# A change to a kernel

A Trainium2 kernel in raw Bass. Each change is traced through the code before it is run; then its result is given, and at the end why.

## The inputs

From the reference program:

~~~python
kernel_name = 'mk_adaln_ffn_d1_seqx_r8_534d3f'
~~~

The reference program's inputs, by name, type and shape:

~~~text
x: float32 [128, 32, 512]
cond_512: float32 [128, 64]
L0_cond_weights: float32 [4, 32, 32, 3]
L0_cond_biases: float32 [4, 32]
L0_cond_mod_w: float32 [4, 32, 64]
L0_cond_mod_b: float32 [4, 32]
L0_ffn_gate_w: float32 [16, 512]
L0_ffn_bias: float32 [16]
L0_ffn_Wg: float32 [16, 256, 512]
L0_ffn_Wu: float32 [16, 256, 512]
L0_ffn_Wd: float32 [16, 512, 256]
L0_ffn_Sg: float32 [256, 512]
L0_ffn_Su: float32 [256, 512]
L0_ffn_Sd: float32 [512, 256]
~~~

## The kernel

This version passes the check below. Parts that the changes do not touch are left out, as marked.

~~~python
from contextlib import ExitStack
import concourse.bass as bass
from concourse import mybir
P = 128
F32 = mybir.dt.float32
F32R = mybir.dt.float32r
BF16 = mybir.dt.bfloat16
I32 = mybir.dt.int32
U32 = mybir.dt.uint32
ALU = mybir.AluOpType
ACT = mybir.ActivationFunctionType
AX_X = mybir.AxisListType.X
def mk_adaln_ffn(nc, x, styleT, cw, cb, modT, mod_b, gateT, ebias, Wup, Wdn, Sup, Sdn, out):
    B, C, L = x.shape
    NL, _, _, K = cw.shape
    SD = styleT.shape[0]
    E, _, HC, I2 = Wup.shape
    I, H = I2 // 2, HC * P
    TOPK = 4
    T = B * C
    G = T // P
    NB = P // C
    IC = I // P
    JOB = 2 * P
    MAXJOBS = T // JOB
    assert 2 * MAXJOBS == T // P
    COLS = T // P
    PAD = 2 * P
    TAPS = (3, 6, 3, 6)
    TAP0 = (0, 3, 9, 12)
    NT = sum(TAPS)
    UP, SAME, DOWN, SQ = K, K + 1, K + 3, K + 6
    NM = K + 6
    Q = P // C
    W = 2 * L // Q
    SCALE = 1.0 / float(C * K * K) ** 0.5
    assert L == 512 and H == L and C * NB == P and 2 * I == 512 and NL == 4 and K == 3
    JOBS = TOPK * T // JOB + E
    BK = (1 / 8, 3 / 8, 3 / 8, 1 / 8)
    UPK = tuple(2 * b for b in BK)
    x_rows = x.rearrange("b c l -> (b c) l")
    h_rows = nc.dram_tensor("h_rows", [T + PAD, H], F32, kind="Internal").ap()
    lists = nc.dram_tensor("lists", [P * E * COLS, 2], F32, kind="Internal").ap()
    with ExitStack() as ctx:
        def sb(name, shape, dt=F32):
            return ctx.enter_context(nc.sbuf_tensor(name, shape, dt))
        def sem(name):
            return ctx.enter_context(nc.semaphore(name))
        bank = [ctx.enter_context(nc.psum_tensor(f"bank{i}", [P, 512], F32)) for i in range(8)]
# ... lines 50 to 85 left out
        wup = [[sb(f"wup{b}_{x}", [P, HC, 2 * I], F32R) for x in ("hi", "lo")] for b in range(2)]
        wdn = [[sb(f"wdn{b}_{x}", [P, IC, H], F32R) for x in ("hi", "lo")] for b in range(2)]
# ... lines 88 to 100 left out
        xt = [sb("xt_hi", [P, 2, HC, P], F32R), sb("xt_lo", [P, 2, HC, P], F32R)]
        sg = sb("sg", [P, 2, I])
        z = sb("z", [P, 2, I])
        zt = [sb("zt_hi", [P, 2, IC, P], F32R), sb("zt_lo", [P, 2, IC, P], F32R)]
# ... lines 105 to 111 left out
        tsum = sb("tsum", [P, 1])
# ... lines 113 to 128 left out
        before = sb("before", [P, E + 1, E])
        iota_b = sb("iota_b", [P, E + 1], I32)
        iota_bf = sb("iota_bf", [P, E + 1])
        spread = sb("spread", [P, 4, E + 1, E])
        job0 = sb("job0", [P, E + 1])
        rank = sb("rank", [P, E + 1])
        found = sb("found", [P, E + 1, E])
        order = sb("order", [P, E + 1])
        first = sb("first", [P, E + 1])
        beyond = sb("beyond", [P, E + 1])
        table = sb("table", [P, E + 1, 5], I32)
        ahalf = sb("ahalf", [P, E // 2])
        pairs = sb("pairs", [P, 1])
        meta = sb("meta", [P, 3], I32)
        all_ids = sb("all_ids", [P, E * COLS], I32)
        gid = sb("gid", [P, 2, 1], I32)
        sid = sb("sid", [P, 2, 1], I32)
        sid_next = sb("sid_next", [P, 2, 1], I32)
        xg = sb("xg", [P, 2, H])
        yb = sb("yb", [P, 2, H])
        names = ("style_loaded taps_loaded bias_loaded gate_loaded iota_done consts_done dve_step taps_ready mats_ready wsqt_ready "
                 "s_psum diag_t wts_hi wts_lo dem_psum sqrt_done s_ready scales_ready "
                 "raw_loaded w_hi w_lo fill_written "
                 "x_loaded0 x_loaded1 base_loaded0 base_loaded1 x0_hi x0_lo "
                 "l0_done l1_done l2_done l3_done t1_ready t2_ready t3_ready h_ready "
                 "x1_ready x1_stacked x2_ready x3_ready xt_t xt_hi xt_lo up_done sg_ready z_ready "
                 "logits_done sig_ready mask_ready prefix_done place_ready zt_t zt_hi zt_lo down_done "
                 "o_ready h_written0 h_written1 o_written0 o_written1 scattered0 scattered1 "
                 "lists_loaded count_done table_ready ids_ready logit_ready "
                 "gather_id b_gathered0 b_gathered1 b_xt_t b_xt_hi b_xt_lo b_up b_sg b_z b_zt_t b_zt_hi b_zt_lo "
                 "b_down b_y scatter_id b_added0 b_added1 landed_pool landed_act landed_dve landed_pe landed_sp").split()
        S = {n: sem(n) for n in names}
        LANDS = {nc.gpsimd.engine: "pool", nc.scalar.engine: "act", nc.vector.engine: "dve", nc.tensor.engine: "pe"}
        def land(eng):
            eng.sem_inc(S[f"landed_{LANDS[eng.engine]}"], 1)
        def hi_passes(pe, dst, terms):
            for n, (lhs, rhs, data_moves) in enumerate(terms):
                for a in range(2):
                    r = pe.matmul(dst, lhs[a if data_moves else 0], rhs[0 if data_moves else a],
                                  start=n == 0 and a == 0, stop=False)
            return r
        def lo_passes(pe, dst, terms, last=True):
            for n, (lhs, rhs, data_moves) in enumerate(terms):
                r = pe.matmul(dst, lhs[0 if data_moves else 1], rhs[1 if data_moves else 0],
                              start=False, stop=last and n == len(terms) - 1)
            return r
        def in_lists(value, least, most):
            return nc.s_assert_within(value, least, most, skip_runtime_bounds_check_because=
                                      "an expert has at most MAXJOBS jobs, so its columns are its own in the lists")
        def routed(eng, first_job, other_jobs):
            eng.wait_ge(S["table_ready"], 1)
            turns = eng.value_load(meta[0:1, 0:1], min_val=1, max_val=E // 2)
            experts = eng.value_load(meta[0:1, 1:2], min_val=1, max_val=E)
            with eng.Fori(0, turns) as p:
                first = eng.value_load(table[0:1, bass.ds(p * 2, 1), 2], min_val=0, max_val=JOBS)
                for u in range(2):
                    i = p * 2 + u
                    def one():
                        at = first_job(i, first, 1 - u)
                        end = eng.value_load(table[0:1, bass.ds(i, 1), 3], min_val=1, max_val=JOBS)
                        with eng.If(first + 1 < end):
                            other_jobs(first, end, at, 1 - u)
                        land(eng)
                        return end
                    if u == 0:
                        first = one()
# ... lines 195 to 197 left out
        MATRICES = ((0, 0, K), (1, SAME, 2), (2, DOWN, 3), (None, UP, 1))
# ... lines 199 to 212 left out
        def of_matrices(src, at, m):
            return big[:, at:at + m].rearrange("p t q c -> p (t q c)") if src is None else bank[src][:, 0:m * P]
        block = ctx.enter_context(nc.Block())
        @block.sync
        def _(sp):
# ... lines 218 to 233 left out
            def stack(g):
                sp.wait_ge(S["x1_ready"], g * 2 + 2)
                if not (isinstance(g, int) and g == 0):
                    sp.wait_ge(S["l1_done"], g * 2)
                for q, (plane, src, dst) in enumerate(((1, 0, 1), (0, 0, 0), (1, 0, 0), (0, 1, 0))):
                    n = W - src - dst
                    for b in range(NB):
                        sp.dma_start(x1[C * q:C * q + C, :, b, dst:dst + n].bitcast(F32),
                                     x1p[C * b:C * b + C, :, plane, src:src + n].bitcast(F32)).then_inc(S["x1_stacked"], 16)
# ... lines 243 to 245 left out
            sp.dma_start(xraw[:, 0, :], x_rows[P * 2:P * 3, :]).then_inc(S["x_loaded0"], 16)
            def body(g, par, k, head=False, tail=0):
                if tail < 2:
                    if tail < 1 or g < G - 1:
# ... lines 250 to 264 left out
            def load_expert(number):
                sp.dma_start(wraw[:], Wup[bass.ds(number, 1)].rearrange("a p c i -> p (a c) i")).then_inc(S["raw_loaded"], 16)
                sp.dma_start(wdraw[:], Wdn[bass.ds(number, 1)].rearrange("a p c h -> p (a c) h")).then_inc(S["raw_loaded"], 16)
            body(0, 0, 0, head=True)
            body(1, 1, None)
            body(2, 0, None)
            sp.wait_ge(S["w_lo"], HC + IC)
            load_expert(0)
            with sp.Fori(1, (G - 4) // 2) as it:
# ... lines 274 to 285 left out
            with sp.Fori(0, experts) as i:
                sp.wait_ge(S["w_lo"], (i + 2) * (HC + IC))
                load_expert(sp.value_load(table[0:1, bass.ds(i + 1, 1), 0], min_val=0, max_val=E - 1))
            sp.wait_ge(S["raw_loaded"], (experts + 2) * 32)
            sp.sem_inc(S["landed_sp"], 1)
        @block.gpsimd
        def _(pool):
# ... lines 293 to 308 left out
            def scatter(g, par):
                pool.wait_ge(S["place_ready"], g + 1)
                land(pool)
                for k in range(TOPK):
                    pool.indirect_dma_start(
                        out=lists, out_offset=bass.IndirectOffsetOnAxis(ap=place[:, par, k:k + 1], axis=0),
                        in_=entry[:, par, k, :], in_offset=None).then_inc(S[f"scattered{par}"], 16)
# ... lines 316 to 322 left out
            def column(i):
                return pool.value_load(table[0:1, bass.ds(i, 1), 1], min_val=0, max_val=(E - 1) * COLS)
            def gather(u):
                pool.indirect_dma_start(out=xg[:, u, :], out_offset=None, in_=h_rows,
                                        in_offset=bass.IndirectOffsetOnAxis(ap=gid[:, u, :], axis=0)).then_inc(S[f"b_gathered{u}"], 16)
            for u in range(2):
                pool.tensor_copy(gid[:, u, :], all_ids[:, u:u + 1]).then_inc(S["gather_id"], 1)
            pool.wait_ge(S["gather_id"], 2)
            for u in range(2):
                gather(u)
            pool.wait_ge(S["o_written0"], 16 * (G // 2))
            pool.wait_ge(S["o_written1"], 16 * (G // 2))
            def add(u):
                pool.indirect_dma_start(out=out, out_offset=bass.IndirectOffsetOnAxis(ap=sid[:, u, :], axis=0),
                                        in_=yb[:, u, :], in_offset=None, compute_op=ALU.add).then_inc(S[f"b_added{u}"], 16)
            def add_last(j):
                pool.wait_ge(S["b_added0"], 16 * (j + 1))
                pool.wait_ge(S["b_added1"], 16 * (j + 1))
                pool.wait_ge(S["scatter_id"], j * 4 + 2)
                land(pool)
                for u in range(2):
                    pool.tensor_copy(sid[:, u, :], sid_next[:, u, :]).then_inc(S["scatter_id"], 1)
                for u in range(2):
                    pool.wait_ge(S["scatter_id"], j * 4 + 4)
                    pool.wait_ge(S["b_y"], j * 2 + (1 + u))
                    land(pool)
                    add(u)
            def job(j, here, ahead):
                for u in range(2):
                    pool.wait_ge(S[f"b_gathered{u}"], 16 * (j + 1))
                    land(pool)
                    pool.tensor_copy(gid[:, u, :], all_ids[:, bass.ds(ahead + u, 1)]).then_inc(S["gather_id"], 1)
                for u in range(2):
                    pool.wait_ge(S["gather_id"], j * 2 + (3 + u))
                    pool.wait_ge(S["b_xt_t"], j * 2 + (1 + u))
                    land(pool)
                    gather(u)
                add_last(j)
                for u in range(2):
                    pool.tensor_copy(sid_next[:, u, :], all_ids[:, bass.ds(here + u, 1)]).then_inc(S["scatter_id"], 1)
# ... lines 363 to 377 left out
            pool.wait_ge(S["b_added1"], 16 * (jobs + 2))
            pool.wait_ge(S["b_gathered0"], 16 * (jobs + 1))
            pool.wait_ge(S["b_gathered1"], 16 * (jobs + 1))
        @block.scalar
        def _(act):
            def weights_hi(n, b, c):
                dst = wup[b][0][:, c, :] if c < HC else wdn[b][0][:, c - HC, :]
                raw = wraw[:, c, :] if c < HC else wdraw[:, c - HC, :]
                if c == 0:
                    act.wait_ge(S["raw_loaded"], n * 32 + 32)
                act.activation(dst, raw, ACT.Copy).then_inc(S["w_hi"], 1)
            for q in range(Q):
                act.dma_start(modb[C * q:C * q + C, :], mod_b.rearrange("l c -> c l"), allow_slow_non_contiguous=True).then_inc(S["bias_loaded"], 16)
                act.dma_start(cbias[C * q:C * q + C, :], cb.rearrange("l c -> c l"), allow_slow_non_contiguous=True).then_inc(S["bias_loaded"], 16)
            act.dma_start(biasrow[:], ebias.rearrange("(a e) -> a e", a=1).broadcast_to([P, E])).then_inc(S["bias_loaded"], 16)
            act.wait_ge(S["taps_ready"], 1)
            matrices(act, range(Q // 2, Q), lambda dst, src: act.activation(dst, src, ACT.Copy)).then_inc(S["mats_ready"], 1)
            for n, (src, at, m) in enumerate(MATRICES):
                act.wait_ge(S["diag_t"], n + 1) if src is not None else act.wait_ge(S["mats_ready"], 2)
                act.activation(cwt[0][:, at:at + m, :].rearrange("p t m -> p (t m)"), of_matrices(src, at, m),
                               ACT.Copy).then_inc(S["wts_hi"], 1)
            def first_in(g, par, k):
                act.wait_ge(S[f"x_loaded{par}"], 16 * (k + 1))
                land(act)
                act.activation(x0[0][:, 1:L + 1], xraw[:, par, :], ACT.Copy, scale=own[:, 0, bass.ds(g, 1)]).then_inc(S["x0_hi"], 1)
            def evac(g, samples, src, dst, l, done):
                for n, b in enumerate(samples):
                    r = act.activation(dst[:, n], src[:, n], ACT.Identity, scale=cA[:, l, bass.ds(g * NB + b, 1)],
                                       bias=cB[:, l, bass.ds(g * NB + b, 1)])
                r.then_inc(done, 1)
            def layer0(g):
                act.wait_ge(S["l0_done"], g + 1)
                if not (isinstance(g, int) and g == 0):
                    act.wait_ge(S["x1_ready"], g * 2)
                land(act)
                act.activation(t1[:], bank[0][:].rearrange("p (w two) -> p two w", two=2), ACT.Identity,
                               scale=own[:, 1, bass.ds(g, 1)], bias=own[:, 2, bass.ds(g, 1)]).then_inc(S["t1_ready"], 1)
            def body(g, par, k, tail=0):
                early = isinstance(g, int)
                stage = not (early and g == 0)
                if stage:
                    act.wait_ge(S["xt_t"], g)
                    act.activation(xt[0][:, 0].rearrange("p q (b c) -> p q b c", b=NB),
                                   bank[5][:].rearrange("p (b q c) -> p q b c", b=NB, q=Q), ACT.Copy).then_inc(S["xt_hi"], 1)
                if tail < 1:
                    layer0(g + 1)
# ... lines 424 to 434 left out
                if stage:
                    act.wait_ge(S["up_done"], g)
                    if not (early and g == 1):
                        act.wait_ge(S["z_ready"], g - 1)
                    act.activation(sg[:, 0, :], bank[6][:, 0:I], ACT.Sigmoid).then_inc(S["sg_ready"], 1)
                for ph in range(2):
                    if ph == 1 and stage:
                        act.wait_ge(S["zt_t"], g)
                        act.activation(zt[0][:, 0].rearrange("p c t -> p (c t)"), bank[7][:, 0:I], ACT.Copy).then_inc(S["zt_hi"], 1)
                    if tail < 2:
                        act.wait_ge(S["l2_done"], g * 2 + (ph + 1))
# ... lines 446 to 450 left out
                if stage:
                    act.wait_ge(S["logit_ready"], g)
                    if not (early and g == 1):
                        act.wait_ge(S["mask_ready"], g - 1)
                    act.activation(sig[:], logit[:], ACT.Sigmoid).then_inc(S["sig_ready"], 1)
                if tail < 2:
                    act.wait_ge(S["l3_done"], g + 1)
                    if not (early and g < 2):
                        act.wait_ge(S[f"h_written{par}"], k[0] * (16 * Q))
                        act.wait_ge(S["xt_t"], g - 1)
# ... lines 461 to 466 left out
                           scale=SCALE * SCALE, bias=epsb[:]).then_inc(S["sqrt_done"], 1)
            act.wait_ge(S["gate_loaded"], 16)
            act.activation(gwt[:, :, 0, :], gnat[:], ACT.Copy).then_inc(S["wts_hi"], 1)
            act.wait_ge(S["scales_ready"], 1)
            layer0(0)
            first_in(1, 1, 0)
            for c in range(HC + IC):
                weights_hi(0, 0, c)
            act.wait_ge(S["scales_ready"], 2)
            for g in range(3):
                body(g, g % 2, (g // 2, (g + 1) // 2))
            with act.Fori(0, (G - 6) // 2) as it:
                body(it * 2 + 3, 1, (it + 1, it + 2))
                body(it * 2 + 4, 0, (it + 2, it + 2))
            for g in range(G - 3, G + 1):
                body(g, g % 2, (g // 2, (g + 1) // 2), tail=max(0, g - G + 2))
            for c in range(HC + IC):
                weights_hi(1, 1, c)
            def turned_in(j, u):
                act.wait_ge(S["b_xt_t"], j * 2 + (u + 1))
                act.activation(xt[0][:, u].rearrange("p c t -> p (c t)"), bank[4 + u][:], ACT.Copy).then_inc(S["b_xt_hi"], 1)
            for u in range(2):
                turned_in(0, u)
            def job(j, ahead, b):
                def w(*chunks):
                    for c in chunks if ahead is not None else ():
                        weights_hi(ahead, 1 - b, c)
                def gate(u):
                    act.wait_ge(S["b_up"], j * 2 + (u + 1))
                    act.activation(sg[:, u, :], bank[u][:, 0:I], ACT.Sigmoid).then_inc(S["b_sg"], 1)
                def z_in(u):
                    act.wait_ge(S["b_zt_t"], j * 2 + (u + 1))
                    act.activation(zt[0][:, u].rearrange("p c t -> p (c t)"), bank[2 + u][:, 0:I], ACT.Copy).then_inc(S["b_zt_hi"], 1)
                gate(0)
                w(0)
                z_in(0)
                w(1)
                gate(1)
                turned_in(j + 1, 0)
                w(2)
                z_in(1)
                w(3)
                turned_in(j + 1, 1)
                w(4, 5)
            def first_job(i, first, b):
                job(first, i + 2, b)
            def other_jobs(first, end, at, b):
                with act.Fori(first + 1, end) as j:
                    job(j, None, b)
            routed(act, first_job, other_jobs)
        @block.vector
        def _(dve):
            count = [0]
            def link(ins):
                ins.then_inc(S["dve_step"], 1)
                count[0] += 1
                dve.wait_ge(S["dve_step"], count[0])
            flat = lambda a: a.rearrange("p l i k -> p (l i) k")
            dve.memset(zrow[:], 0.0)
            dve.memset(epsb[:], 1e-8)
            dve.memset(big[:].rearrange("p t b c -> p (t b c)"), 0.0)
            for a in range(2):
                dve.memset(x0[a][:, 0:L + 2:L + 1].bitcast(F32), 0.0)
                dve.memset(x1[:, a, :, 0:W:W - 1].bitcast(F32), 0.0)
                dve.memset(x2[a][:, :, W:W + 2].bitcast(F32), 0.0)
                dve.memset(x3[a][:, 1, :, 0:1].bitcast(F32), 0.0)
            link(dve.memset(cum[:].rearrange("p a e -> p (a e)"), 0.0))
            dve.wait_ge(S["iota_done"], 9)
            link(dve.memset(all_lists[:].rearrange("p n w -> p (n w)"), 0.0))
            dve.tensor_copy(all_lists[:, :, 0].rearrange("p (n a) -> p n a", a=2),
                            pad_i[:].rearrange("p (n a) -> p n a", n=1).broadcast_to([P, E * COLS // 2, 2]))
            link(dve.tensor_copy(iota_e[:], iota_ei[:]))
            dve.tensor_copy(tok[:], tok_i[:])
            dve.tensor_scalar(region[:], iota_e[:], float(T), None, ALU.mult)
            link(dve.tensor_scalar(thresh[:], iota_e[:], float(JOB), None, ALU.mult))
            link(dve.tensor_copy(iota_bf[:], iota_b[:]))
            dve.tensor_tensor(before[:], iota_bf[:].rearrange("p (i a) -> p i a", a=1).broadcast_to([P, E + 1, E]),
                              iota_e[:].rearrange("p (a e) -> p a e", a=1).broadcast_to([P, E + 1, E]), ALU.is_gt)
            dve.memset(tsum[:], 0.0).then_inc(S["consts_done"], 1)
            def owns(n, a):
                for b in range(NB):
                    rows = slice(C * b, C * b + C)
                    r = dve.tensor_copy(own[rows, n, :], a[rows, 0, :].rearrange("p (g b) -> p g b", b=NB)[:, :, b])
                return r
            dve.wait_ge(S["taps_loaded"], 16 * Q)
            for l in (0, 2):
# ... lines 553 to 572 left out
            link(ins)
            dve.memset(tsum[:], 0.0).then_inc(S["taps_ready"], 1)
            matrices(dve, range(Q // 2), dve.tensor_copy).then_inc(S["mats_ready"], 1)
            dve.wait_ge(S["s_psum"], 1)
# ... lines 577 to 583 left out
            for n, (src, at, m) in enumerate(MATRICES):
                dve.wait_ge(S["wts_hi"], n + 1)
                dve.tensor_tensor(cwt[1][:, at:at + m, :].rearrange("p t m -> p (t m)"), of_matrices(src, at, m),
                                  cwt[0][:, at:at + m, :].rearrange("p t m -> p (t m)").bitcast(F32), ALU.subtract).then_inc(S["wts_lo"], 1)
            def first_in(g, par, k):
                dve.wait_ge(S["x0_hi"], g + 1)
                dve.scalar_tensor_tensor(out=x0[1][:, 1:L + 1], in0=xraw[:, par, :], scalar=own[:, 0, bass.ds(g, 1)],
                                         in1=x0[0][:, 1:L + 1].bitcast(F32), op0=ALU.mult, op1=ALU.subtract).then_inc(S["x0_lo"], 1)
            first_in(0, 0, None)
            dve.wait_ge(S["sqrt_done"], 1)
            def inverse(l):
                return dve.reciprocal(d[:, l:l + 2].rearrange("p l g -> p (l g)"), dv[:, l:l + 2].rearrange("p l g -> p (l g)"))
# ... lines 596 to 608 left out
            link(dve.tensor_scalar(edge[:], s[:, 2, :], cbias[:, 1:2], -UPK[0], ALU.mult, ALU.mult))
            dve.memset(tsum[:], 0.0).then_inc(S["scales_ready"], 1)
            dve.wait_ge(S["wts_hi"], len(MATRICES) + 1)
            dve.tensor_tensor(gwt[:, :, 1, :], gnat[:], gwt[:, :, 0, :].bitcast(F32), ALU.subtract).then_inc(S["wts_lo"], 1)
            def weights_lo(n, b, c):
                dst = wup[b][1][:, c, :] if c < HC else wdn[b][1][:, c - HC, :]
                hi = wup[b][0][:, c, :] if c < HC else wdn[b][0][:, c - HC, :]
                raw = wraw[:, c, :] if c < HC else wdraw[:, c - HC, :]
                dve.wait_ge(S["w_hi"], n * (HC + IC) + (c + 1))
                dve.tensor_tensor(dst, raw, hi.bitcast(F32), ALU.subtract).then_inc(S["w_lo"], 1)
            base = [count[0], 0, None]
            def step(ins):
                base[1] += 1
                ins.then_inc(S["dve_step"], 1)
                dve.wait_ge(S["dve_step"], base[0] + base[1] if base[2] is None else base[2] + base[1])
            def minus(lo, src, hi):
                return dve.tensor_tensor(lo, src, hi.bitcast(F32), ALU.subtract)
            def layer0(g):
                dve.wait_ge(S["t1_ready"], g + 1)
                if not (isinstance(g, int) and g == 0):
                    dve.wait_ge(S["x1_stacked"], g * (16 * Q * NB))
                dve.tensor_copy(x1p[:, 0], t1[:]).then_inc(S["x1_ready"], 1)
                dve.wait_ge(S["x1_ready"], g * 2 + 1)
                minus(x1p[:, 1], t1[:], x1p[:, 0]).then_inc(S["x1_ready"], 1)
            def body(g, par, k, tail=0):
                early = isinstance(g, int)
# ... lines 635 to 646 left out
                if stage:
                    dve.wait_ge(S["xt_hi"], g)
                    turned = lambda a: a[:, 0].rearrange("p q (b c) -> p q b c", b=NB)
                    dve.tensor_tensor(turned(xt[1]), bank[5][:].rearrange("p (b q c) -> p q b c", b=NB, q=Q),
                                      turned(xt[0]).bitcast(F32), ALU.subtract).then_inc(S["xt_lo"], 1)
                if tail < 1:
                    layer0(g + 1)
                if tail < 2:
                    for ph in range(2):
# ... lines 656 to 662 left out
                        dve.wait_ge(S["x2_ready"], g * 4 + (2 * ph + 1))
                        minus(x2[1][:, two, 0:W], t2[:, two, :], x2[0][:, two, 0:W]).then_inc(S["x2_ready"], 1)
                if stage:
                    dve.wait_ge(S["sg_ready"], g)
                    step(dve.tensor_tensor(z[:, 0, :], sg[:, 0, :], bank[6][:, 0:I], ALU.mult))
                    dve.tensor_tensor(z[:, 0, :], z[:, 0, :], bank[6][:, I:2 * I], ALU.mult).then_inc(S["z_ready"], 1)
                for ph in range(2):
                    if ph == 1 and stage:
                        dve.wait_ge(S["zt_hi"], g)
                        dve.tensor_tensor(zt[1][:, 0].rearrange("p c t -> p (c t)"), bank[7][:, 0:I],
                                          zt[0][:, 0].rearrange("p c t -> p (c t)").bitcast(F32), ALU.subtract).then_inc(S["zt_lo"], 1)
                    if tail < 2:
                        two = slice(2 * ph, 2 * ph + 2)
# ... lines 676 to 689 left out
                        if ph == 1:
                            minus(x3[1][half, 1, :, 0], t3f[half], x3[0][half, 1, :, 0])
                        minus(planes[1], turned, planes[0]).then_inc(S["x3_ready"], 1)
                if stage:
                    dve.wait_ge(S["logits_done"], g)
# ... lines 695 to 753 left out
            dve.tensor_scalar(beyond[:], iota_bf[:], rank[:, E:E + 1], job0[:, E:E + 1], ALU.is_ge, ALU.mult)
            dve.tensor_scalar(ahalf[:], iota_e[:, 0:E // 2], 2.0, rank[:, E:E + 1], ALU.mult, ALU.is_lt)
            link(dve.tensor_tensor(found[:], found[:], rows(some), ALU.mult))
            dve.reduce_sum(pairs[:], ahalf[:], AX_X)
            dve.tensor_tensor(spread[:, 2], found[:], rows(iota_e[:]), ALU.mult)
            link(dve.tensor_tensor(spread[:, 3], found[:], rows(job0[:, 0:E]), ALU.mult))
            dve.reduce_sum(order[:], spread[:, 2], AX_X)
            link(dve.reduce_sum(first[:], spread[:, 3], AX_X))
            dve.tensor_copy(meta[:, 0:1], pairs[:])
            dve.tensor_copy(meta[:, 1:2], rank[:, E:E + 1])
            dve.tensor_copy(meta[:, 2:3], job0[:, E:E + 1])
            dve.tensor_copy(table[:, :, 0], order[:])
            dve.tensor_scalar(table[:, :, 1], order[:], float(COLS), None, ALU.mult)
            link(dve.tensor_tensor(first[:], first[:], beyond[:], ALU.add))
            dve.tensor_copy(table[:, :, 2], first[:])
            dve.tensor_scalar(table[:, 0:E, 4], first[:, 1:E + 1], 1.0, None, ALU.subtract)
            dve.tensor_copy(table[:, 0:E, 3], first[:, 1:E + 1]).then_inc(S["table_ready"], 1)
            for c in range(3):
                weights_lo(1, 1, c)
            dve.wait_ge(S["lists_loaded"], 16)
            dve.tensor_copy(all_ids[:], all_lists[:, :, 0]).then_inc(S["ids_ready"], 1)
            for c in range(3, HC + IC):
                weights_lo(1, 1, c)
            def turned_in(j, u):
                dve.wait_ge(S["b_xt_hi"], j * 2 + (u + 1))
                dve.tensor_tensor(xt[1][:, u].rearrange("p c t -> p (c t)"), bank[4 + u][:],
                                  xt[0][:, u].rearrange("p c t -> p (c t)").bitcast(F32), ALU.subtract).then_inc(S["b_xt_lo"], 1)
            dve.memset(tsum[:], 0.0).then_inc(S["b_zt_lo"], 2)
            dve.memset(yb[:].rearrange("p u h -> p (u h)"), 0.0).then_inc(S["b_y"], 2)
            for u in range(2):
                turned_in(0, u)
            def job(j, ahead, b, at):
                def w(*chunks):
                    for c in chunks if ahead is not None else ():
                        weights_lo(ahead, 1 - b, c)
                def glu(u):
                    dve.wait_ge(S["b_sg"], j * 2 + (u + 1))
                    dve.tensor_tensor(z[:, u, :], sg[:, u, :], bank[u][:, 0:I], ALU.mult).then_inc(S["dve_step"], 1)
                    dve.wait_ge(S["dve_step"], j * 2 + (count[0] + u + 1))
                    dve.tensor_tensor(z[:, u, :], z[:, u, :], bank[u][:, I:2 * I], ALU.mult).then_inc(S["b_z"], 1)
                def z_in(u):
                    dve.wait_ge(S["b_zt_hi"], j * 2 + (u + 1))
                    dve.tensor_tensor(zt[1][:, u].rearrange("p c t -> p (c t)"), bank[2 + u][:, 0:I],
                                      zt[0][:, u].rearrange("p c t -> p (c t)").bitcast(F32), ALU.subtract).then_inc(S["b_zt_lo"], 1)
                def weighted(u):
                    dve.wait_ge(S["b_down"], j * 2 + (u + 1))
                    dve.wait_ge(S[f"b_added{u}"], 16 * (j + 2))
                    dve.tensor_scalar(yb[:, u, :], bank[6 + u][:], all_lists[:, bass.ds(at + u, 1), 1], None,
                                      ALU.mult).then_inc(S["b_y"], 1)
                glu(0)
                w(0)
                z_in(0)
                w(1)
                glu(1)
                turned_in(j + 1, 0)
                w(2)
                z_in(1)
                w(3)
                weighted(0)
                turned_in(j + 1, 1)
                weighted(1)
                w(4, 5)
            def first_job(i, first, b):
                at = dve.value_load(table[0:1, bass.ds(i, 1), 1], min_val=0, max_val=(E - 1) * COLS)
                job(first, i + 2, b, at)
                return at
            def other_jobs(first, end, at, b):
                with dve.Fori(first + 1, end) as j:
                    job(j, None, b, in_lists((j - first) * 2 + at, 0, E * COLS - 2))
            routed(dve, first_job, other_jobs)
        @block.tensor
        def _(pe):
            pe.wait_ge(S["style_loaded"], 32)
            for l in range(NL):
                r = pe.matmul(bank[4][:, l * B:(l + 1) * B], modwt[:, l].rearrange("d a c -> d (a c)"), styt[:], start=True, stop=True)
            r.then_inc(S["s_psum"], 1)
            pe.wait_ge(S["iota_done"], 9)
            pe.wait_ge(S["mats_ready"], 2)
            for dst, at, n in [m for m in MATRICES if m[0] is not None] + [(5, SQ, 4)]:
                for t in range(n):
                    r = pe.transpose(bank[dst][:, P * t:P * t + P], big[:, at + t].rearrange("p q c -> p (q c)"), ident[:])
                r.then_inc(S["diag_t"], 1)
            pe.wait_ge(S["wsqt_ready"], 1)
            for l in range(NL):
                r = pe.matmul(bank[4][:, l * B:(l + 1) * B], wsqt[:, l, :], s2[:, l, :], start=True, stop=True)
            r.then_inc(S["dem_psum"], 1)
            def up(u, b):
                return [([x[:, u, c, :] for x in xt], [w[:, c, :] for w in wup[b]], False) for c in range(HC)]
            def down(u, b):
                return [([x[:, u, c, :] for x in zt], [w[:, c, :] for w in wdn[b]], False) for c in range(IC)]
            def turn_z(u, dst):
                for c in range(IC):
                    r = pe.transpose(dst[:, P * c:P * c + P], z[:, u, P * c:P * c + P], ident[:])
                return r
            def layer0(g):
                if isinstance(g, int) and g == 0:
                    pe.wait_ge(S["wts_lo"], len(MATRICES))
                else:
                    pe.wait_ge(S["t1_ready"], g)
                same = [([w[:, k, :] for w in cwt], [x[:, k:k + L] for x in x0], True) for k in range(K)]
                pe.wait_ge(S["x0_hi"], g + 1)
                hi_passes(pe, bank[0][:], same)
                pe.wait_ge(S["x0_lo"], g + 1)
                lo_passes(pe, bank[0][:], same).then_inc(S["l0_done"], 1)
            def columns(m, rows, data):
                return [w[0:rows, m, :] for w in cwt], [data(a) for a in range(2)], True
            def body(g, par, tail=0):
# ... lines 861 to 866 left out
                if not (early and g < 2):
                    pe.wait_ge(S["mask_ready"], g - 1)
                    pe.wait_ge(S["zt_lo"], g - 1)
                    pe.matmul(bank[7][:, 0:E], tri[:], mask[:], start=True, stop=False)
                    pe.matmul(bank[7][:, 0:E], ones[:], cum[:, par, :], start=False, stop=True).then_inc(S["prefix_done"], 1)
                if stage:
                    pe.wait_ge(S["h_ready"], g)
# ... lines 874 to 878 left out
                if tail < 2:
# ... lines 880 to 885 left out
                    for ph in range(2):
# ... lines 887 to 890 left out
                        hi_passes(pe, dst, terms)
                        lo_passes(pe, dst, terms).then_inc(S["l1_done"], 1)
                if stage:
                    if early and g == 1:
                        pe.wait_ge(S["w_lo"], HC + IC)
                    else:
                        pe.wait_ge(S["z_ready"], g - 1)
                    pe.wait_ge(S["xt_hi"], g)
                    hi_passes(pe, bank[6][:], up(0, 0))
                    pe.wait_ge(S["xt_lo"], g)
                    lo_passes(pe, bank[6][:], up(0, 0)).then_inc(S["up_done"], 1)
                if tail < 2:
                    if stage:
                        pe.wait_ge(S["t3_ready"], g * 2)
                    for ph in range(2):
# ... lines 906 to 915 left out
                        if ph == 1:
                            lo_passes(pe, bank[1][:, 0:NB], first)
                        lo_passes(pe, dst, terms).then_inc(S["l2_done"], 1)
                if stage:
                    pe.wait_ge(S["z_ready"], g)
                    if not (early and g == 1):
                        pe.wait_ge(S["place_ready"], g - 1)
                    turn_z(0, bank[7]).then_inc(S["zt_t"], 1)
                if stage:
                    if tail < 1:
# ... lines 926 to 935 left out
                    pe.wait_ge(S["zt_hi"], g)
                    hi_passes(pe, bank[5][:], down(0, 0))
                    pe.wait_ge(S["zt_lo"], g)
                    lo_passes(pe, bank[5][:], down(0, 0)).then_inc(S["down_done"], 1)
                if tail < 2:
                    pe.wait_ge(S["t2_ready"], g * 2 + 1)
                    dst = bank[1][:].rearrange("p (b w) -> p b w", b=NB)
                    terms = [columns(DOWN, P, lambda a: x3[a][:, 1, :, 0:W // 2]),
                             columns(DOWN + 1, P, lambda a: x3[a][:, 0, :, 1:W // 2 + 1]),
                             columns(DOWN + 2, P, lambda a: x3[a][:, 1, :, 1:W // 2 + 1])]
                    pe.wait_ge(S["x3_ready"], g * 4 + 3)
                    hi_passes(pe, dst, terms)
                    pe.wait_ge(S["x3_ready"], g * 4 + 4)
                    lo_passes(pe, dst, terms).then_inc(S["l3_done"], 1)
            layer0(0)
            for g in range(3):
                body(g, g % 2)
            with pe.Fori(0, (G - 6) // 2) as it:
                body(it * 2 + 3, 1)
                body(it * 2 + 4, 0)
            body(G - 3, 1)
            body(G - 2, 0)
            body(G - 1, 1, tail=1)
            body(G, 0, tail=2)
            body(G + 1, 1, tail=3)
            pe.wait_ge(S["place_ready"], G)
            pe.matmul(bank[7][:, 0:E], ones[:], cum[:, G % 2, :], start=True, stop=True).then_inc(S["count_done"], 1)
            def turn_in(j, u):
                pe.wait_ge(S[f"b_gathered{u}"], 16 * (j + 1))
                if isinstance(j, int):
                    pe.wait_ge(S["o_ready"], G)
                else:
                    pe.wait_ge(S["b_xt_lo"], j * 2 + (u - 1))
                for c in range(HC):
                    r = pe.transpose(bank[4 + u][:, P * c:P * c + P], xg[:, u, P * c:P * c + P], ident[:])
                r.then_inc(S["b_xt_t"], 1)
            pe.wait_ge(S["w_lo"], 2 * (HC + IC))
            for u in range(2):
                turn_in(0, u)
            def job(j, ahead, b):
                pe.wait_ge(S["b_zt_lo"], j * 2 + 2)
                if ahead is not None:
                    pe.wait_ge(S["w_lo"], ahead * (HC + IC))
                pe.wait_ge(S["b_xt_hi"], j * 2 + 1)
                hi_passes(pe, bank[0][:], up(0, b))
                pe.wait_ge(S["b_xt_lo"], j * 2 + 1)
                lo_passes(pe, bank[0][:], up(0, b)).then_inc(S["b_up"], 1)
                pe.wait_ge(S["b_y"], j * 2 + 2)
                pe.wait_ge(S["b_xt_hi"], j * 2 + 2)
                hi_passes(pe, bank[1][:], up(1, b))
                pe.wait_ge(S["b_z"], j * 2 + 1)
                turn_z(0, bank[2]).then_inc(S["b_zt_t"], 1)
                pe.wait_ge(S["b_xt_lo"], j * 2 + 2)
                lo_passes(pe, bank[1][:], up(1, b)).then_inc(S["b_up"], 1)
                turn_in(j + 1, 0)
                pe.wait_ge(S["b_zt_hi"], j * 2 + 1)
                hi_passes(pe, bank[6][:], down(0, b))
                pe.wait_ge(S["b_zt_lo"], j * 2 + 3)
                lo_passes(pe, bank[6][:], down(0, b)[:1], last=False)
                pe.wait_ge(S["b_z"], j * 2 + 2)
                turn_z(1, bank[3]).then_inc(S["b_zt_t"], 1)
                turn_in(j + 1, 1)
                lo_passes(pe, bank[6][:], down(0, b)[1:]).then_inc(S["b_down"], 1)
                pe.wait_ge(S["b_zt_hi"], j * 2 + 2)
                hi_passes(pe, bank[7][:], down(1, b))
                pe.wait_ge(S["b_zt_lo"], j * 2 + 4)
                lo_passes(pe, bank[7][:], down(1, b)).then_inc(S["b_down"], 1)
            def first_job(i, first, b):
                job(first, i + 2, b)
            def other_jobs(first, end, at, b):
                with pe.Fori(first + 1, end) as j:
                    job(j, None, b)
            routed(pe, first_job, other_jobs)
def _laid_out(inputs):
    import numpy as np
    x, style, mod_w, gate = (inputs[n] for n in ("x", "cond_512", "L0_cond_mod_w", "L0_ffn_gate_w"))
    Wg, Wu, Wd, Sg, Su, Sd = (inputs[f"L0_ffn_{n}"] for n in ("Wg", "Wu", "Wd", "Sg", "Su", "Sd"))
    NB = P // x.shape[1]
    E, I, H = Wg.shape
    up = lambda g, u: np.concatenate([g, u], -2).swapaxes(-1, -2).reshape(*g.shape[:-2], P, H // P, 2 * I)
    down = lambda d: d.swapaxes(-1, -2).reshape(*d.shape[:-2], I // P, P, H).swapaxes(-2, -3)
    modT = mod_w.transpose(2, 0, 1)[:, :, None, :]
    return {
        "x": x,
        "styleT": style.T,
        "cw": inputs["L0_cond_weights"],
        "cb": inputs["L0_cond_biases"],
        "modT": np.broadcast_to(modT, (*modT.shape[:2], NB, modT.shape[3])),
        "mod_b": inputs["L0_cond_mod_b"],
        "gateT": gate.T.reshape(P, H // P, E),
        "ebias": inputs["L0_ffn_bias"],
        "Wup": up(Wg, Wu),
        "Wdn": down(Wd),
        "Sup": up(Sg, Su),
        "Sdn": down(Sd),
    }
def kernel(**inputs):
# ... lines 1033 to 1035 left out
    from concourse.bass_utils import run_bass_kernel_spmd as _run
    nc = _bacc.Bacc("TRN2", target_bir_lowering=False, num_devices=1)
    arrays, args = {}, []
    for name, laid in _laid_out({n: _np.asarray(a) for n, a in inputs.items()}).items():
        a = _np.ascontiguousarray(laid)
        arrays[f"in_{name}"] = a
        args.append(nc.dram_tensor(f"in_{name}", a.shape, _mybir.dt.from_np(a.dtype), kind="ExternalInput").ap())
    B, C, L = inputs["x"].shape
    out = nc.dram_tensor("out_rows", [B * C + 256, L], _mybir.dt.float32, kind="ExternalOutput").ap()
# ... lines 1045 to 1048 left out
~~~

## The check

Each version is built for the chip and then run in the instruction-level simulator with its race detector on. The run must end, and the outputs must be finite and agree with the reference within bounds. A version can fail by a data race, a semaphore race, a deadlock, NaN or inf, wrong values, a read of memory that it has not written, or a refusal by the build. The simulator fills memory that was never written with NaN and refuses most reads of bytes that still belong to an earlier tile. The race detector takes semaphore waits and drains, with what follows from them, as order. Queue order serves between TensorE's matmuls and transposes, except in the row-tile case below; on another engine it does not order a compute instruction's write after an earlier compute instruction's read, whatever the distance. It also counts as data races, when nothing orders them, two engines on one PSUM bank and 32-partition quadrant, reads included; two matmuls from different row tiles of one tiling mode into one bank and quadrant; and two Pool instructions in which different Q7 cores both read or both write the same 16 partitions, the cores being counted from each operand's start partition. A wait on an engine's compute instruction covers its earlier compute instructions. Most reads of SBUF or PSUM bytes last written under another tensor's name are refused, padding included.

## Change 1, to the kernel above

~~~diff
--- before.py
+++ after.py
@@ -155,7 +155,7 @@
                  "logits_done sig_ready mask_ready prefix_done place_ready zt_t zt_hi zt_lo down_done "
                  "o_ready h_written0 h_written1 o_written0 o_written1 scattered0 scattered1 "
                  "lists_loaded count_done table_ready ids_ready logit_ready "
-                 "gather_id b_gathered0 b_gathered1 b_xt_t b_xt_hi b_xt_lo b_up b_sg b_z b_zt_t b_zt_hi b_zt_lo "
+                 "gather_id b_gathered0 b_gathered1 b_xt_t b_xt_hi b_xt_lo b_gate b_up b_sg b_z b_zt_hi b_zt_lo "
                  "b_down b_y scatter_id b_added0 b_added1 landed_pool landed_act landed_dve landed_pe landed_sp").split()
         S = {n: sem(n) for n in names}
         LANDS = {nc.gpsimd.engine: "pool", nc.scalar.engine: "act", nc.vector.engine: "dve", nc.tensor.engine: "pe"}
@@ -491,23 +491,22 @@
                 def w(*chunks):
                     for c in chunks if ahead is not None else ():
                         weights_hi(ahead, 1 - b, c)
-                def gate(u):
-                    act.wait_ge(S["b_up"], j * 2 + (u + 1))
-                    act.activation(sg[:, u, :], bank[u][:, 0:I], ACT.Sigmoid).then_inc(S["b_sg"], 1)
-                def z_in(u):
-                    act.wait_ge(S["b_zt_t"], j * 2 + (u + 1))
-                    act.activation(zt[0][:, u].rearrange("p c t -> p (c t)"), bank[2 + u][:, 0:I], ACT.Copy).then_inc(S["b_zt_hi"], 1)
+                def gate(c):
+                    act.wait_ge(S["b_gate"], j * 2 + (c + 1))
+                    act.activation(sg[:, c, :], bank[0][:, JOB * c:JOB * c + JOB], ACT.Sigmoid).then_inc(S["b_sg"], 1)
+                def z_in(c):
+                    act.wait_ge(S["b_z"], j * 2 + (c + 1))
+                    act.activation(zt[0][:, :, c, :], z[:, c, :].rearrange("p (u t) -> p u t", u=2), ACT.Copy).then_inc(S["b_zt_hi"], 1)
                 gate(0)
                 w(0)
                 z_in(0)
                 w(1)
                 gate(1)
-                turned_in(j + 1, 0)
                 w(2)
                 z_in(1)
-                w(3)
-                turned_in(j + 1, 1)
-                w(4, 5)
+                for u in range(2):
+                    turned_in(j + 1, u)
+                w(3, 4, 5)
             def first_job(i, first, b):
                 job(first, i + 2, b)
             def other_jobs(first, end, at, b):
@@ -778,7 +777,6 @@
                 dve.wait_ge(S["b_xt_hi"], j * 2 + (u + 1))
                 dve.tensor_tensor(xt[1][:, u].rearrange("p c t -> p (c t)"), bank[4 + u][:],
                                   xt[0][:, u].rearrange("p c t -> p (c t)").bitcast(F32), ALU.subtract).then_inc(S["b_xt_lo"], 1)
-            dve.memset(tsum[:], 0.0).then_inc(S["b_zt_lo"], 2)
             dve.memset(yb[:].rearrange("p u h -> p (u h)"), 0.0).then_inc(S["b_y"], 2)
             for u in range(2):
                 turned_in(0, u)
@@ -786,15 +784,15 @@
                 def w(*chunks):
                     for c in chunks if ahead is not None else ():
                         weights_lo(ahead, 1 - b, c)
-                def glu(u):
-                    dve.wait_ge(S["b_sg"], j * 2 + (u + 1))
-                    dve.tensor_tensor(z[:, u, :], sg[:, u, :], bank[u][:, 0:I], ALU.mult).then_inc(S["dve_step"], 1)
-                    dve.wait_ge(S["dve_step"], j * 2 + (count[0] + u + 1))
-                    dve.tensor_tensor(z[:, u, :], z[:, u, :], bank[u][:, I:2 * I], ALU.mult).then_inc(S["b_z"], 1)
-                def z_in(u):
-                    dve.wait_ge(S["b_zt_hi"], j * 2 + (u + 1))
-                    dve.tensor_tensor(zt[1][:, u].rearrange("p c t -> p (c t)"), bank[2 + u][:, 0:I],
-                                      zt[0][:, u].rearrange("p c t -> p (c t)").bitcast(F32), ALU.subtract).then_inc(S["b_zt_lo"], 1)
+                def glu(c):
+                    dve.wait_ge(S["b_sg"], j * 2 + (c + 1))
+                    dve.tensor_tensor(z[:, c, :], sg[:, c, :], bank[0][:, JOB * c:JOB * c + JOB], ALU.mult).then_inc(S["dve_step"], 1)
+                    dve.wait_ge(S["b_up"], j * 2 + (c + 1))
+                    dve.wait_ge(S["dve_step"], j * 2 + (count[0] + c + 1))
+                    dve.tensor_tensor(z[:, c, :], z[:, c, :], bank[1][:, JOB * c:JOB * c + JOB], ALU.mult).then_inc(S["b_z"], 1)
+                def z_in(c):
+                    dve.wait_ge(S["b_zt_hi"], j * 2 + (c + 1))
+                    minus(zt[1][:, :, c, :], z[:, c, :].rearrange("p (u t) -> p u t", u=2), zt[0][:, :, c, :]).then_inc(S["b_zt_lo"], 1)
                 def weighted(u):
                     dve.wait_ge(S["b_down"], j * 2 + (u + 1))
                     dve.wait_ge(S[f"b_added{u}"], 16 * (j + 2))
@@ -805,14 +803,12 @@
                 z_in(0)
                 w(1)
                 glu(1)
-                turned_in(j + 1, 0)
-                w(2)
                 z_in(1)
-                w(3)
+                for u in range(2):
+                    turned_in(j + 1, u)
                 weighted(0)
-                turned_in(j + 1, 1)
                 weighted(1)
-                w(4, 5)
+                w(2, 3, 4, 5)
             def first_job(i, first, b):
                 at = dve.value_load(table[0:1, bass.ds(i, 1), 1], min_val=0, max_val=(E - 1) * COLS)
                 job(first, i + 2, b, at)
@@ -973,33 +969,37 @@
             for u in range(2):
                 turn_in(0, u)
             def job(j, ahead, b):
-                pe.wait_ge(S["b_zt_lo"], j * 2 + 2)
+                tokens = [x.rearrange("p u c t -> p c u t") for x in xt]
+                def up_turned(col):
+                    return [([w[:, c, col:col + P] for w in wup[b]], [x[:, c] for x in tokens], True) for c in range(HC)]
                 if ahead is not None:
                     pe.wait_ge(S["w_lo"], ahead * (HC + IC))
-                pe.wait_ge(S["b_xt_hi"], j * 2 + 1)
-                hi_passes(pe, bank[0][:], up(0, b))
-                pe.wait_ge(S["b_xt_lo"], j * 2 + 1)
-                lo_passes(pe, bank[0][:], up(0, b)).then_inc(S["b_up"], 1)
-                pe.wait_ge(S["b_y"], j * 2 + 2)
                 pe.wait_ge(S["b_xt_hi"], j * 2 + 2)
-                hi_passes(pe, bank[1][:], up(1, b))
-                pe.wait_ge(S["b_z"], j * 2 + 1)
-                turn_z(0, bank[2]).then_inc(S["b_zt_t"], 1)
-                pe.wait_ge(S["b_xt_lo"], j * 2 + 2)
-                lo_passes(pe, bank[1][:], up(1, b)).then_inc(S["b_up"], 1)
-                turn_in(j + 1, 0)
-                pe.wait_ge(S["b_zt_hi"], j * 2 + 1)
-                hi_passes(pe, bank[6][:], down(0, b))
-                pe.wait_ge(S["b_zt_lo"], j * 2 + 3)
-                lo_passes(pe, bank[6][:], down(0, b)[:1], last=False)
-                pe.wait_ge(S["b_z"], j * 2 + 2)
-                turn_z(1, bank[3]).then_inc(S["b_zt_t"], 1)
-                turn_in(j + 1, 1)
-                lo_passes(pe, bank[6][:], down(0, b)[1:]).then_inc(S["b_down"], 1)
-                pe.wait_ge(S["b_zt_hi"], j * 2 + 2)
-                hi_passes(pe, bank[7][:], down(1, b))
-                pe.wait_ge(S["b_zt_lo"], j * 2 + 4)
-                lo_passes(pe, bank[7][:], down(1, b)).then_inc(S["b_down"], 1)
+                for c in range(IC):
+                    for n, done in enumerate(("b_gate", "b_up")):
+                        dst = bank[n][:, JOB * c:JOB * c + JOB].rearrange("p (u t) -> p u t", u=2)
+                        terms = up_turned(I * n + P * c)
+                        for k, (lhs, rhs, _) in enumerate(terms):
+                            for a in range(2):
+                                pe.matmul(dst, lhs[a], rhs[0], start=k == 0 and a == 0, stop=False)
+                        if c == 0 and n == 0:
+                            pe.wait_ge(S["b_xt_lo"], j * 2 + 2)
+                        for k, (lhs, rhs, _) in enumerate(terms):
+                            r = pe.matmul(dst, lhs[0], rhs[1], start=False, stop=k == HC - 1)
+                        r.then_inc(S[done], 1)
+                for u in range(2):
+                    turn_in(j + 1, u)
+                for c in range(IC):
+                    for u in range(2):
+                        if c == 0:
+                            pe.wait_ge(S["b_y"], j * 2 + (u + 1))
+                        pe.wait_ge(S["b_zt_hi"], j * 2 + (c + 1))
+                        for a in range(2):
+                            pe.matmul(bank[6 + u][:], zt[0][:, u, c, :], wdn[b][a][:, c, :], start=c == 0 and a == 0, stop=False)
+                        pe.wait_ge(S["b_zt_lo"], j * 2 + (c + 1))
+                        r = pe.matmul(bank[6 + u][:], zt[1][:, u, c, :], wdn[b][0][:, c, :], start=False, stop=c == IC - 1)
+                        if c == IC - 1:
+                            r.then_inc(S["b_down"], 1)
             def first_job(i, first, b):
                 job(first, i + 2, b)
             def other_jobs(first, end, at, b):
~~~

### Trace

**Step 1. Hunks in order.**
- Names: `b_zt_t` goes, `b_gate` comes.
- ACT `job`: `gate(c)` reads `bank[0]` columns 256c to 256c+255 after `b_gate`. `z_in(c)` reads SBUF `z[:, c, :]` after `b_z` and writes `zt[0][:, :, c, :]`. Both `turned_in(j + 1, u)` calls come after `z_in(1)`.
- DVE setup: the `b_zt_lo` increment of 2 is removed.
- DVE `job`: `glu(c)` reads `bank[0]`, then `bank[1]` after `b_up`. `z_in(c)` makes `zt[1]` from `z`. The calls are reordered.
- PE `job`: up products come out transposed (weights stationary, two token blocks moving). Gate goes to `bank[0]` and up to `bank[1]`, one half per `c`. The `turn_z` calls go, and the down passes write `bank[6 + u]`.

**Step 2. Names and shapes.** I = 256, IC = 2, HC = 4, JOB = 256. All printed users of `b_zt_t` are removed; the first phase uses `zt_t`, a different name. `w[:, c, col:col + P]` is 128x128. `x[:, c]` of the rearranged tokens is [128, 2, 128], so 256 moving columns. `dst` is [128, 2, 128] fp32, which is 1 KiB and half of one bank. The column start is 256n + 128c, at most 384, inside 512. `zt[0][:, :, c, :]` is [128, 2, 128] and matches `z[:, c, :]` split by `u`. ACT and DVE may access both PSUM and SBUF. The shapes agree.

**Step 3. Arithmetic.** `z[:, c, :]` now holds intermediate rows 128c to 128c+127 on partitions, with the tokens of u = 0 and 1 along the free axis. `zt[:, u, c, :]` was [intermediate in chunk c, token], so the copy needs no transpose. The terms are w_hi·x_hi, w_lo·x_hi and w_hi·x_lo, as before. The down product also has three terms per `c`, with `start` only at c = 0, a = 0. The values look right if the order holds.

**Step 4. Does the `start` of c = 1 damage c = 0?** The Trainium skill's PSUM page says that a first matmul clears the written bits of the whole 2 KiB bank on its quadrants, but not the data. `bank[0]` sees the full c = 0 group, ending with `stop=k == HC - 1`, before the c = 1 group starts, and no further accumulation goes to the first half. The data of c = 0 stays. `bank[1]` behaves alike, so this suspicion closes.

**Step 5. Semaphore counts.** In job 0, `b_gate` reaches 1 after c = 0 and 2 after c = 1; `gate(0)` waits for 1 and `gate(1)` for 2. `b_up`, `b_sg`, `b_z` and `b_zt_hi` each gain 2 per job, and the waits are j·2 + (c + 1). `b_zt_lo` now starts at 0 and PE waits for j·2 + 1 and j·2 + 2, which fits the removed increment. `dve_step` gains two per job, matching `j * 2 + (count[0] + c + 1)`. `b_y` starts at 2; job 0 waits for 1 and 2, and job 1 for 3 and 4, which `weighted` of job 0 supplies. The counts of a middle job j = 5 agree: `b_gate` 11 and 12.

**Step 6. Is there a cycle?** PE issues all up passes without needing ACT or DVE beyond `b_xt_hi` and `b_xt_lo` at j·2 + 2. Then `turn_in(j + 1, u)` waits for `b_gathered` and for `b_xt_lo` at j·2 + u + 1, already met. The pool gather for j + 1 needs only `b_xt_t` at j·2 + 1 + u, plus ids. ACT reaches `turned_in` after `z_in(1)`, which needs DVE `glu(1)`; that needs only `b_sg` and `b_up`. PE's down passes need `b_zt_hi` and `b_zt_lo`, both issued before the calls that wait for `b_down`. No cycle shows.

**Step 7. Who holds `bank[0]` while PE goes on?** In job 0, PE at c = 0, n = 0 ends with `r.then_inc(S["b_gate"], 1)`. It then runs c = 0, n = 1 into `bank[1]`, then c = 1, n = 0 into `bank[0][:, 256:512]`. The only waits inside these loops are `if c == 0 and n == 0: pe.wait_ge(S["b_xt_lo"], j * 2 + 2)`.

Meanwhile ACT passes `act.wait_ge(S["b_gate"], j * 2 + (c + 1))` with value 1 and runs Sigmoid over `bank[0][:, 0:256]`. Is that read ordered before the c = 1 write to `bank[0]`? That would need PE to wait for `b_sg` or something after it. PE next waits on `b_gathered` and `b_xt_lo` in `turn_in`, after the c = 1 writes. So no wait orders the pair.

The columns differ, but the bank and all four quadrants are the same. The PSUM page calls for a guard by bank and quadrant and reports that disjoint columns collide too, and the check counts the pair as a race.

**Step 8. The same on DVE.** `glu(0)` reads `bank[0][:, 0:256]` after `b_sg` 1, and `bank[1][:, 0:256]` after `b_up` 1. PE's c = 1 writes to both banks are unordered with these reads. ACT against DVE is fine: ACT's `gate(1)` comes after `z_in(0)`, whose wait for `b_z` 1 implies that `glu(0)` is done with both banks. `glu(1)` follows `b_sg` 2, so the two never overlap on `bank[0]`.

**Step 9. Between jobs.** PE's first write to `bank[0]` in job j + 1 waits for `b_xt_hi` at (j + 1)·2 + 2. ACT gives it after `z_in(1)` of job j, which waited for `b_z` at j·2 + 2, so all `glu` reads are over. Job 1's boundary closes. For the overwrite of `zt[0]`, ACT's `z_in(0)` of job j + 1 follows `gate(0)`, whose `b_gate` comes from a PE instruction behind job j's down passes. The overwrite of `xt` waits for `b_xt_t`, raised by PE after the up passes. `w(0)` of the weights follows `gate(0)`, so the last down reads of the other buffer are complete. These close.

**Step 10. Omitted lines.** Parts of `routed` and of the earlier phase are left out. They cannot supply a PE wait between two instructions inside the printed loop of `job`.

**Step 11. Weighing.** Shapes, values, counts and the boundaries between jobs hold. The missing order between PE's c = 1 writes and the reads of c = 0 by ACT and DVE in `bank[0]` and `bank[1]` is present in every job. The first pair met is ACT's `gate(0)` in the first job against the c = 1 gate matmuls. The forecast is a data race by PSUM bank conflict.

Verdict before the run: it fails with a data race (chance of passing: 4 in 100).

### Result

The version failed with a data race.

~~~text
PsumBankConflict: PSUM bank conflict (core 0): Activation READ(bank0) and the earlier PE WRITE(bank0) both use PSUM bank 0, partitions 0-31, and nothing orders them: the earlier instruction is PE instruction #2395 and engine Activation is only synchronized with PE instructions through #2377.
Prior Instruction I-4329 :  PE Matmult out=[dt.float32@bank0_set+256:[[512, 128], [1, 256]]] in=[dt.float32r@xt_hi_set+256:[[1024, 128], [512, 2], [1, 128]], dt.float32r@wup1_lo_set+1152:[[2048, 128], [1, 128]]] start_tensor_calc=False stop_tensor_calc=False tile_size=(128, 128) tile_position=(0, 0) 
Current Instruction I-1571 : ACT Activation wait:S[b_gate]>=R[Activation_tmp_1568] out=[dt.float32@sg_set:[[512, 128], [1, 256]]] in=[dt.float32@bank0_set:[[512, 128], [1, 256]], 0, 1, 0] func=ActivationFunctionType.Sigmoid  update:S[b_sg]++1
~~~

## Trying a fix

Steps 7 and 8 found this fault. PE #2395 writes `bank0_set+256`, the c = 1 gate half, while ACT's Sigmoid reads `bank0_set` and knows PE only through #2377. A repair must separate both banks' halves; banks 2 and 3, freed by dropping `turn_z`, do so without extra waits.

~~~diff
--- before.py
+++ after.py
@@ -494,5 +494,5 @@
                 def gate(c):
                     act.wait_ge(S["b_gate"], j * 2 + (c + 1))
-                    act.activation(sg[:, c, :], bank[0][:, JOB * c:JOB * c + JOB], ACT.Sigmoid).then_inc(S["b_sg"], 1)
+                    act.activation(sg[:, c, :], bank[2 * c][:, 0:JOB], ACT.Sigmoid).then_inc(S["b_sg"], 1)
                 def z_in(c):
                     act.wait_ge(S["b_z"], j * 2 + (c + 1))
@@ -787,8 +787,8 @@
                 def glu(c):
                     dve.wait_ge(S["b_sg"], j * 2 + (c + 1))
-                    dve.tensor_tensor(z[:, c, :], sg[:, c, :], bank[0][:, JOB * c:JOB * c + JOB], ALU.mult).then_inc(S["dve_step"], 1)
+                    dve.tensor_tensor(z[:, c, :], sg[:, c, :], bank[2 * c][:, 0:JOB], ALU.mult).then_inc(S["dve_step"], 1)
                     dve.wait_ge(S["b_up"], j * 2 + (c + 1))
                     dve.wait_ge(S["dve_step"], j * 2 + (count[0] + c + 1))
-                    dve.tensor_tensor(z[:, c, :], z[:, c, :], bank[1][:, JOB * c:JOB * c + JOB], ALU.mult).then_inc(S["b_z"], 1)
+                    dve.tensor_tensor(z[:, c, :], z[:, c, :], bank[2 * c + 1][:, 0:JOB], ALU.mult).then_inc(S["b_z"], 1)
                 def z_in(c):
                     dve.wait_ge(S["b_zt_hi"], j * 2 + (c + 1))
@@ -978,5 +978,5 @@
                 for c in range(IC):
                     for n, done in enumerate(("b_gate", "b_up")):
-                        dst = bank[n][:, JOB * c:JOB * c + JOB].rearrange("p (u t) -> p u t", u=2)
+                        dst = bank[2 * c + n][:, 0:JOB].rearrange("p (u t) -> p u t", u=2)
                         terms = up_turned(I * n + P * c)
                         for k, (lhs, rhs, _) in enumerate(terms):
~~~

Each half and product now has its own bank among 0 to 3, so no PE write meets a pending read within a job. Between jobs, `b_xt_hi` follows every `glu` read. The new risk is earlier users of banks 2 and 3; the PE wait for `w_lo` at 2 * (HC + IC) should come after them. Counts are unchanged, and a fault hidden behind the first remains possible but less likely. Chance of passing: 88 in 100.

The patched version passed the check.

The run confirms that the bank conflict is gone and that no other fault shows, though not on a chip. The patch cures the fault and keeps the overlap; it gives up banks 2 and 3 within a job. "A repair must separate both banks' halves" is too strong: a PE wait for `b_z` at j·2 + 1 before the c = 1 matmuls would order the pairs too. That `w_lo` covers earlier users of those banks rests partly on left-out lines.

## Why change 1 failed

The deciding rule, in the check and the Trainium skill's PSUM page, is order by bank and quadrant, not by column. In the passing kernel each `bank[u]` was filled whole before its reads, and each job began behind `b_zt_lo` at j·2 + 2. On a chip an overlap raises `PSUM_COLLISION` and mostly gives the reader wrong data, disjoint columns included.

The trace in hindsight. Step 7 decided it: it named the reported pair and the missing PE wait.

Step 6 has false words, none affecting the outcome. Up passes "without needing ACT or DVE beyond `b_xt_hi` and `b_xt_lo`": with `ahead` set they also wait for `w_lo`, which DVE raises. The gather "needs only `b_xt_t`", plus ids: it also follows the `b_gathered` waits and the previous `add_last`, with its `b_y` waits. `glu(1)` "needs only `b_sg` and `b_up`": it also waits for `dve_step`.

Step 8's second conflict, DVE reads of `bank[0]` and `bank[1]` against the c = 1 writes, is not in the message; the patched version's bank choice removes it too. That version's pass settles the shape, count and deadlock doubts in the simulator only. Step 10 relied on no left-out line.

To carry over. When one matmul group per PSUM bank is split into column halves so that readers can start early, check that TensorE waits for the readers of the first half before it writes the second half, or that the halves lie in different banks.
